# A change to a kernel

A Trainium2 kernel in raw Bass. Each change is traced through the code before it is run; then its result is given, and at the end why.

## The inputs

The reference program's inputs, by name, type and shape:

~~~text
x: float32 [32, 128, 2048]
cond_128: float32 [32, 128]
fside_S_0: float32 [128]
L0_cond_weight: float32 [128, 32, 9]
L0_cond_c_weight: float32 [128, 128]
L1_cond_W0: float32 [128, 128]
L1_cond_b0: float32 [128]
L1_cond_W1: float32 [128, 128]
L1_cond_b1: float32 [128]
L1_cond_W2: float32 [128, 8]
L1_cond_b2: float32 [8]
L1_cond_weight: float32 [8, 128, 128, 1]
L1_cond_bias_k: float32 [8, 128]
L2_cond_W0: float32 [128, 128]
L2_cond_b0: float32 [128]
L2_cond_W1: float32 [128, 128]
L2_cond_b1: float32 [128]
L2_cond_W2: float32 [128, 8]
L2_cond_b2: float32 [8]
L2_cond_weight: float32 [8, 128, 128, 1]
L2_cond_bias_k: float32 [8, 128]
L3_cond_weight: float32 [128, 32, 9]
L3_cond_c_weight: float32 [128, 128]
~~~

## The kernel

This version passes the check below. Parts that the changes do not touch are left out, as marked.

~~~python
from contextlib import ExitStack
import concourse.bass as bass
from concourse import mybir
F32 = mybir.dt.float32
F32R = mybir.dt.float32r
ALU = mybir.AluOpType
ACT = mybir.ActivationFunctionType
AX = mybir.AxisListType
N, C, L = 32, 128, 2048
G = 4
GC = C // G
TAPS, PAD = 9, 4
PH = C // GC
S = L // PH
SHIFTS = TAPS + PH - 1
TURNS = 3 * SHIFTS
K = 8
D = 128
DMA = 16
# ... lines 20 to 25 stand in the diff
        def sb(name, shape, dt=F32):
            return ctx.enter_context(nc.sbuf_tensor(name, shape, dt))
# ... lines 28 to 33 stand in the diff
        y_lo = sb("y_lo", [C, G, S], F32R)
        z_hi = sb("z_hi", [C, PH, S + 2], F32R)
        z_lo = sb("z_lo", [C, PH, S + 2], F32R)
        out_taps = sb("out_taps", [C, G, S])
        out_planes = sb("out_planes", [C, PH, S])
# ... lines 39 to 42 left out
        mix2_wT = sb("mix2_wT", [C, K, C])
# ... lines 44 to 50 left out
        att_tab = sb("att_tab", [C, N, ATT])
        agg = sb("agg", [C, 2, N])
        bias_tab = sb("bias_tab", [C, N, BIAS])
        ident = sb("ident", [C, C])
# ... lines 55 to 72 stand in the diff
        bias_k = [o1[0:K, 1576 + 128 * l:1704 + 128 * l] for l in range(2)]
        hid = [[o1[:, 1832 + 32 * (2 * l + m):1864 + 32 * (2 * l + m)] for m in range(2)] for l in range(2)]
        op = out_planes[:, :, :].rearrange("c p s -> c (p s)")
        ctx_in = [op[:, 288 + 128 * l:416 + 128 * l] for l in range(2)]
        cond_in = op[0:N, 0:128]
        mix2_in = out_taps[:, 0:G // 2, :].rearrange("o g (k i) -> o (g k) i", i=C)
        soft = sb("soft", [N, 64])
# ... lines 80 to 83 left out
        att_inv = [soft[:, 36 + l:37 + l] for l in range(2)]
        attT_sb = sb("attT_sb", [K, 2, N])
        spread = sb("spread", [N, N, 2 * K])
        ps = ctx.enter_context(nc.psum_tensor("ps", [C, 8, 512], F32))
# ... lines 88 to 97 stand in the diff
        bias_k_in = sem("bias_k_in")
        mix1_arrived = sem("mix1_arrived")
        mix2_arrived = sem("mix2_arrived")
# ... lines 101 to 106 stand in the diff
        taps_lo_done = [sem(f"taps_lo_done{l}") for l in range(2)]
        mlp_rows_in = sem("mlp_rows_in")
# ... lines 109 to 115 stand in the diff
        bias_tab_done = sem("bias_tab_done")
        hidden_psum = sem("hidden_psum")
        hidden_done = sem("hidden_done")
# ... lines 119 to 126 left out
        att_tab_done = sem("att_tab_done")
        agg_psum = sem("agg_psum")
        agg_done = sem("agg_done")
        mixed_psum = sem("mixed_psum")
        mixed_step = sem("mixed_step")
        mix2T_psum = sem("mix2T_psum")
        mix2T_done = sem("mix2T_done")
        halo_done = sem("halo_done")
# ... lines 135 to 140 stand in the diff
        y_hi_done = sem("y_hi_done")
        y_lo_done = sem("y_lo_done")
        mats_step = sem("mats_step")
        prod_done = sem("prod_done")
        prod_summed = sem("prod_summed")
# ... lines 146 to 150 left out
        z_lo_done = sem("z_lo_done")
# ... lines 152 to 160 left out
        def wait(eng, s, value):
            if not isinstance(value, int) or value > 0:
                eng.wait_ge(s, value)
        class Step:
            def __init__(self, half, parity):
                self.half, self.parity, self.i = half, parity, 2 * half + parity
            def has(self, d):
                return not isinstance(self.half, int) or 0 <= self.i + d < N
            def at(self, i):
                return isinstance(self.half, int) and self.i == i
            def par(self, d):
# ... lines 172 to 178 stand in the diff
        def prod_at(t, d):
            if t.at(-d):
                return ps[:, 6:7, 384:512]
            return ps[:, bank(t, d - 1):bank(t, d - 1) + G, 0:C]
        def planes(buf, s):
            return buf[:, PH * s.start:PH * s.stop].rearrange("c (s p) -> c p s", p=PH)
        def half(h):
            return slice(h * S // 2, (h + 1) * S // 2)
# ... lines 187 to 189 left out
        def rows(r):
            return slice(GC * r, GC * r + GC)
        @block.sync
# ... lines 193 to 199 stand in the diff
                sp.wait_ge(out_act, 2 * (b + 1))
                sp.wait_ge(out_dve, 2 * (b + 1))
                wait(sp, out_woven, b)
                for g in range(G):
                    sp.dma_start(out_planes[rows(g), :, :], out_taps[:, g, :])\
                      .then_inc(out_relaid, DMA)
            def store(t, d):
                b = t.i + d
                sp.wait_ge(out_woven, b + 1)
                sp.dma_start(out[b], out_sb[t.par(d)][:, :]).then_inc(out_stored[t.par(d)], DMA)
            def spread_mix_w(t, d):
                b = t.i + d
                sp.wait_ge(prod_hi_done, b + 1)
                sp.wait_ge(prod_lo_done, b + 1)
                wait(sp, mix_done, PH * (b - 1))
                for p in range(PH):
                    sp.dma_start(mix_w[t.par(d)][rows(p), :, :, :].rearrange("o g h z -> o g (h z)").bitcast(F32),
# ... lines 217 to 245 stand in the diff
                if g < 2:
                    sp.wait_ge(out_act, 2 * b + g + 1)
                else:
                    sp.wait_ge(out_dve, 2 * b + g - 1)
                if g == 0:
                    sp.wait_ge(out_woven, b)
                sp.dma_start(out_planes[rows(g), :, :], out_taps[:, g, :])\
                  .then_inc(last_relaid[g], DMA)
            for h in range(2):
                sp.wait_ge(last_woven[h], 1)
                sp.dma_start(out[b, :, h * L // 2:(h + 1) * L // 2], out_sb[b % 2][:, h * L // 2:(h + 1) * L // 2])\
                  .then_inc(out_stored[b % 2], DMA)
            sp.wait_ge(out_stored[0], DMA * (N // 2))
# ... lines 259 to 264 stand in the diff
                wait(pool, out_stored[t.par(d)], DMA * t.pair(d))
# ... lines 266 to 283 stand in the diff
                    pool.memset(w[:, TAPS:SHIFTS, :].bitcast(F32), 0.0).then_inc(taps_zeroed, 1)
# ... lines 285 to 309 stand in the diff
                    act.wait_ge(conv0_done, G * b + g + 1)
                    act.activation(y_hi[:, g, :], ps[:, bank(t, 0) + g, :], ACT.Identity,
                                   bias=bias_tab[:, b, g:g + 1]).then_inc(y_hi_done, 1)
            def high_z(t):
                b = t.i
                if t.at(0):
                    act.wait_ge(bias_tab_done, 3)
                for h in range(2):
                    act.wait_ge(mix_done, PH * b + 2 * h + 2)
                    k = bank(t, 0) + 2 * h
                    act.activation(z_hi[:, 2 * h:2 * h + 2, 1:S + 1], ps[:, k:k + 2, :], ACT.Identity,
                                   bias=bias_tab[:, b, 2 * G:BIAS]).then_inc(z_hi_done, 1)
            def evac_out(t, d):
                b = t.i + d
                wait(act, out_relaid, RELAY * b)
                for g in range(2):
                    act.wait_ge(conv3_done, G * b + g + 1)
                    act.activation(out_taps[:, g, :], ps[:, bank(t, d) + g, :], ACT.Identity,
                                   bias=bias_tab[:, b, G + g:G + g + 1]).then_inc(out_act, 1)
            def weave_last(h):
                s = slice(0, S // 2)
                act.activation(out_sb[1][:, 0:L // 2].rearrange("c (s p) -> c p s", p=PH), out_planes[:, :, s],
                               ACT.Copy).then_inc(last_woven[h], 1)
            def taps_high(l, p):
                act.wait_ge(taps_zeroed, 4 * (l + 1))
# ... lines 335 to 337 left out
            def gelus(m):
                act.wait_ge(hidden_psum, m + 1)
                for l in range(2):
                    act.activation(hid[l][m], ps[:, 6, 64 + 32 * (2 * m + l):96 + 32 * (2 * m + l)], ACT.Gelu,
# ... lines 342 to 411 stand in the diff
            act.wait_ge(out_stored[1], DMA * (N // 2 - 1))
            weave_last(0)
        @block.vector
        def _(dve):
# ... lines 416 to 422 stand in the diff
                for g in range(G):
                    dve.wait_ge(y_hi_done, G * b + g + 1)
                    dve.scalar_tensor_tensor(out=y_lo[:, g, :], in0=ps[:, bank(t, 0) + g, :],
                                             scalar=bias_tab[:, b, g:g + 1],
                                             in1=y_hi[:, g, :].bitcast(F32), op0=ALU.add, op1=ALU.subtract)\
                       .then_inc(y_lo_done, 1)
            def low_z(t):
                b = t.i
                for h in range(2):
                    dve.wait_ge(z_hi_done, 2 * b + h + 1)
                    k = bank(t, 0) + 2 * h
                    dve.scalar_tensor_tensor(out=z_lo[:, 2 * h:2 * h + 2, 1:S + 1], in0=ps[:, k:k + 2, :],
                                             scalar=bias_tab[:, b, 2 * G:BIAS],
                                             in1=z_hi[:, 2 * h:2 * h + 2, 1:S + 1].bitcast(F32),
                                             op0=ALU.add, op1=ALU.subtract).then_inc(z_lo_done, 1)
            def evac_out(t, d):
                b = t.i + d
                wait(dve, out_relaid, RELAY * b)
                for g in range(2, G):
                    dve.wait_ge(conv3_done, G * b + g + 1)
                    dve.tensor_scalar(out_taps[:, g, :], ps[:, bank(t, d) + g, :],
                                      bias_tab[:, b, G + g:G + g + 1], None, ALU.add).then_inc(out_dve, 1)
            def mix_matrices(t, d):
# ... lines 446 to 452 stand in the diff
                        if k:
                            dve.wait_ge(mats_step, 2 * K * b + 2 * (k - 1) + l + 1)
                        inputs = [w[:, k, :], (src if k else ident)[:, :]]
# ... lines 456 to 459 left out
                        dve.scalar_tensor_tensor(out=o, in0=inputs[0], scalar=att_tab[:, b, K * l + k:K * l + k + 1],
                                                 in1=inputs[1], op0=ALU.mult, op1=ALU.add).then_inc(mats_step, 1)
            def split_product(t, d):
                b = t.i + d
                dve.wait_ge(prod_done, G * (b + 1))
                wait(dve, mix_w_spread[t.par(d - 1)], RELAY * (t.pair(d - 1) + 1) if not (t.at(-d)) else 0)
                at = prod_at(t, d)
                dve.tensor_reduce(out=prod_sum[:, :], in_=at.rearrange("m r z -> m z r"), axis=AX.X, op=ALU.add)\
                   .then_inc(prod_summed, 1)
                dve.wait_ge(prod_summed, b + 1)
# ... lines 470 to 472 left out
                                  op=ALU.subtract)\
                   .then_inc(prod_lo_done, 1)
# ... lines 475 to 481 stand in the diff
            def taps_low(l, p):
                dve.wait_ge(taps_hi_done[l], p + 1)
                dve.tensor_tensor(out=phase_columns(taps_lo, l, p), in0=taps_raw[l][:, :, :],
                                  in1=phase_columns(taps_hi, l, p).bitcast(F32), op=ALU.subtract)\
# ... lines 486 to 540 stand in the diff
                dve.wait_ge(att_step, 2 * l + 1)
                dve.tensor_scalar(att[l], att_exp[l], att_inv[l], None, ALU.mult).then_inc(att_step, 1)
            dve.wait_ge(att_step, 4)
            dve.tensor_tensor(out=spread[:, :, :],
# ... lines 545 to 582 stand in the diff
            dve.wait_ge(out_stored[1], DMA * (N // 2 - 1))
            dve.tensor_copy(out_sb[1][:, L // 2:L].rearrange("c (s p) -> c p s", p=PH), out_planes[:, :, S // 2:S])\
               .then_inc(last_woven[1], 1)
        @block.tensor
        def _(pe):
            def conv_turns(first_bank, l, hi, lo, done, turns):
                for n in turns:
                    k, d = n // SHIFTS, n % SHIFTS
                    w, a = ((taps_hi[l], hi), (taps_lo[l], hi), (taps_hi[l], lo))[k]
                    for g in range(G):
                        tile = pe.matmul(ps[:, first_bank + g, :], w[rows(g), d, :],
                                         a[rows(g), d % PH, d // PH:d // PH + S], start=(n == 0), stop=(n == TURNS - 1))
                        if n == TURNS - 1:
                            tile.then_inc(done, 1)
            def conv0(t, turns=range(TURNS)):
# ... lines 598 to 603 stand in the diff
                    part = [n for n in turns if (n >= 2 * SHIFTS) == low]
                    if low and part and part[0] == 2 * SHIFTS:
                        pe.wait_ge(x_lo_done, b + 1)
                    conv_turns(bank(t, 0), 0, x_hi[t.par(0)], x_lo[t.par(0)], conv0_done, part)
            def conv3(t, d, turns=range(TURNS)):
# ... lines 609 to 614 stand in the diff
                pe.wait_ge(mats_step, 2 * K * (b + 1))
                at = prod_at(t, d)
                if t.at(-d):
# ... lines 618 to 623 stand in the diff
            def mix(t):
# ... lines 625 to 631 stand in the diff
                    for h, a in ((0, y_hi), (0, y_lo), (1, y_hi)):
                        for p in range(PH):
                            tile = pe.matmul(ps[:, bank(t, 0) + p, :], w[rows(p), g, h, :], a[rows(p), g, :],
# ... lines 635 to 639 left out
            def one(t):
# ... lines 641 to 647 left out
                if t.has(-1):
                    conv3(t, -1, range(mid, TURNS))
                if t.has(0):
# ... lines 651 to 677 stand in the diff
                if m == 0:
                    pe.wait_ge(condT_done, 1)
                else:
                    pe.wait_ge(hidden_done, 2)
                for l in range(2):
                    at = 64 + 32 * (2 * m + l)
                    last = pe.matmul(ps[:, 6, at:at + 32], mlp_w[l][m], condT if m == 0 else hid[l][0],
                                     start=True, stop=True)
                last.then_inc(hidden_psum, 1)
            def logits():
                pe.wait_ge(hidden_done, 4)
                pe.wait_ge(key_w_in, 2 * DMA)
                pe.wait_ge(key_b_in, 2 * DMA)
                for l in range(2):
                    o = ps[0:N, 6, 192 + K * l:192 + K * l + K]
                    pe.matmul(o, hid[l][1], key_w[l], start=True, stop=False)
                    last = pe.matmul(o, ones[0:1, 0:N], key_b[l], start=False, stop=True)
                last.then_inc(logits_psum, 1)
            zero, first = Step(0, 0), Step(0, 1)
# ... lines 697 to 751 stand in the diff
            for t in ALL[2 * LOOP[1]:]:
                one(t)
# ... lines 754 to 776 left out
~~~

## The check

Each version is built for the chip and then run in the instruction-level simulator with its race detector on. The run must end, and the outputs must be finite and agree with the reference within bounds. A version can fail by a data race, a semaphore race, a deadlock, NaN or inf, wrong values, a read of memory that it has not written, or a refusal by the build. The simulator fills memory that was never written with NaN and refuses most reads of bytes that still belong to an earlier tile.

## Change 1, to the kernel above

~~~diff
--- before.py
+++ after.py
@@ -20,6 +20,7 @@
 RELAY = G * DMA
 ATT = 2 * K
 BIAS = 2 * G + 1
+PLANED = 4
 def conditioned_residual_kernel(nc, x, cond, side, conv0_w, ctx0_w, mix1, mix2, conv3_w, ctx3_w, out):
     ctx = ExitStack()
     with ctx:
@@ -28,6 +29,7 @@
         def sem(name):
             return ctx.enter_context(nc.semaphore(name))
         x_in = [sb(f"x_in{i}", [C, L]) for i in range(2)]
+        x_planes = sb("x_planes", [C, PH, S])
         x_hi = [sb(f"x_hi{i}", [C, PH, S + 2], F32R) for i in range(2)]
         x_lo = [sb(f"x_lo{i}", [C, PH, S + 2], F32R) for i in range(2)]
         y_hi = sb("y_hi", [C, G, S], F32R)
@@ -55,18 +57,19 @@
         fold = sb("fold", [C, GC])
         ones = sb("ones", [GC, C])
         o0, o1 = out_sb[0], out_sb[1]
-        mlp_col = sb("mlp_col", [C, N + 4])
+        mlp_col = sb("mlp_col", [C, N + 5])
+        side_col = mlp_col[:, N + 4:N + 5]
         condT = mlp_col[:, 0:N]
         taps_raw = [sb(f"taps_raw{l}", [C, TAPS, GC]) for l in range(2)]
         conv_in = [o0[:, 288 * l:288 * l + GC * TAPS].rearrange("o (c k) -> o c k", k=TAPS) for l in range(2)]
-        side_groups = o0[0:G, 576:576 + GC]
-        side_steps = o0[0:GC, 608:608 + G * N].rearrange("o (g n) -> o g n", g=G)
-        repeat = [o0[0:GC, 736 + C * l:736 + C * l + C] for l in range(2)]
-        mixed_terms = o0[:, 1024:1024 + N * K].rearrange("c (n k) -> c n k", k=K)
+        columns = [o0[:, 576 + C * l:704 + C * l] for l in range(2)]
+        of_group = sb("of_group", [C, G])
+        ctxT = [o1[:, 512 * l:512 * l + C] for l in range(2)]
+        ctx_cols = [o1[:, 512 * l + C:512 * l + 2 * C].rearrange("c (g n) -> c g n", g=G) for l in range(2)]
+        mixed_terms = o0[:, 1024:1024 + N * K].rearrange("c (k n) -> c k n", k=K)
         mixed_sum = o0[:, 1280:1280 + N]
-        ctx_rep = [o1[:, 512 * l:512 * l + 512] for l in range(2)]
         mlp_w = [[o1[:, 1024 + 256 * l + 128 * m:1152 + 256 * l + 128 * m] for m in range(2)] for l in range(2)]
-        mlp_rows = out_planes[0:4, 0, 160:288]
+        mlp_rows = out_planes[0:5, 0, 160:288]
         mlp_b = [[mlp_col[:, N + 2 * l + m:N + 2 * l + m + 1] for m in range(2)] for l in range(2)]
         key_w = [o1[:, 1544 + K * l:1544 + K * l + K] for l in range(2)]
         key_b = [o1[0:1, 1560 + K * l:1560 + K * l + K] for l in range(2)]
@@ -88,10 +91,7 @@
         conv_w_in = [sem(f"conv_w_in{l}") for l in range(2)]
         ctx_w_in = [sem(f"ctx_w_in{l}") for l in range(2)]
         cond_arrived = sem("cond_arrived")
-        side_in = sem("side_in")
-        repeat_done = sem("repeat_done")
-        sideT_psum = sem("sideT_psum")
-        side_steps_done = sem("side_steps_done")
+        columns_done = sem("columns_done")
         hidden_w_in = [sem(f"hidden_w_in{m}") for m in range(2)]
         key_w_in = sem("key_w_in")
         key_b_in = sem("key_b_in")
@@ -101,6 +101,7 @@
         ident_step = sem("ident_step")
         bias_tab_zeroed = sem("bias_tab_zeroed")
         fold_done = sem("fold_done")
+        of_group_done = sem("of_group_done")
         taps_zeroed = sem("taps_zeroed")
         taps_raw_step = [sem(f"taps_raw_step{l}") for l in range(2)]
         taps_hi_done = [sem(f"taps_hi_done{l}") for l in range(2)]
@@ -109,7 +110,9 @@
         condT_psum = sem("condT_psum")
         condT_done = sem("condT_done")
         ctxT_psum = sem("ctxT_psum")
-        ctx_rep_done = sem("ctx_rep_done")
+        ctxT_done = sem("ctxT_done")
+        ctx_psum = sem("ctx_psum")
+        ctx_cols_done = sem("ctx_cols_done")
         gelu_tables = sem("gelu_tables")
         exp_tables = sem("exp_tables")
         bias_psum = sem("bias_psum")
@@ -135,6 +138,7 @@
         x0_halves = [sem(f"x0_half{h}") for h in range(2)]
         x0_high = sem("x0_high")
         x_loaded = [sem(f"x_loaded{i}") for i in range(2)]
+        x_planed = sem("x_planed")
         x_hi_done = sem("x_hi_done")
         x_lo_done = sem("x_lo_done")
         conv0_done = sem("conv0_done")
@@ -172,7 +176,7 @@
                 return (self.parity + d) % 2
             def pair(self, d):
                 return self.half + (self.parity + d) // 2
-        LOOP = (1, (N - 4) // 2)
+        LOOP = (2, (N - 4) // 2)
         ALL = [Step(i // 2, i % 2) for i in range(N + 1)]
         def bank(t, d):
             return G * t.par(d)
@@ -193,7 +197,10 @@
         def _(sp):
             def load_x(t, d):
                 b = t.i + d
-                wait(sp, x_lo_done, b - 1)
+                if isinstance(b, int) and b - 2 < PLANED:
+                    wait(sp, x_lo_done, b - 1)
+                else:
+                    sp.wait_ge(x_planed, b - 1 - PLANED)
                 sp.dma_start(x_in[t.par(d)][:, :], x[b]).then_inc(x_loaded[t.par(d)], DMA)
             def relay_out(t, d):
                 b = t.i + d
@@ -217,29 +224,43 @@
                                  prod[:, :, :].rearrange("m h z -> m (h z)").bitcast(F32))\
                       .then_inc(mix_w_spread[t.par(d)], DMA)
             def one(t):
-                if t.has(-2) and not t.at(N + 1):
+                if t.has(-2):
                     relay_out(t, -2)
-                if t.has(-2) and not t.at(N + 1):
+                if t.has(4):
+                    load_x(t, 4)
+                if t.has(-2):
                     store(t, -2)
                 if t.has(1):
                     spread_mix_w(t, 1)
-                if t.has(4):
-                    load_x(t, 4)
-            sp.dma_start(conv_in[0], conv0_w).then_inc(conv_w_in[0], DMA)
+            def early(t):
+                if t.has(-2):
+                    relay_out(t, -2)
+                    store(t, -2)
+                spread_mix_w(t, 1)
+                load_x(t, 3)
             for h in range(2):
                 sp.dma_start(x_in[0][:, h * L // 2:(h + 1) * L // 2], x[0, :, h * L // 2:(h + 1) * L // 2])\
                   .then_inc(x0_halves[h], DMA)
+            for l, m in enumerate((mix1, mix2)):
+                sp.dma_start(mlp_w[l][0], m[0]).then_inc(hidden_w_in[0], DMA)
+            sp.dma_start(mlp_rows[4:5, :], side.rearrange("(a c) -> a c", a=1)).then_inc(mlp_rows_in, DMA)
+            for l, m in enumerate((mix1, mix2)):
+                sp.dma_start(mlp_w[l][1], m[2]).then_inc(hidden_w_in[1], DMA)
+            for l, w in enumerate((ctx0_w, ctx3_w)):
+                sp.dma_start(ctx_in[l], w).then_inc(ctx_w_in[l], DMA)
             sp.dma_start(conv_in[1], conv3_w).then_inc(conv_w_in[1], DMA)
-            sp.dma_start(x_in[1][:, :], x[1]).then_inc(x_loaded[1], DMA)
             sp.dma_start(mix2_in, mix2[6].rearrange("k o i -> o k i")).then_inc(mix2_arrived, DMA)
             sp.dma_start(mix1_w[:, :, :], mix1[6].rearrange("k o i -> o k i")).then_inc(mix1_arrived, DMA)
+            sp.dma_start(x_in[1][:, :], x[1]).then_inc(x_loaded[1], DMA)
             zero = Step(0, 0)
             load_x(zero, 2)
             spread_mix_w(zero, 0)
+            load_x(zero, 3)
             spread_mix_w(zero, 1)
-            load_x(zero, 3)
-            load_x(zero, 4)
-            for t in ALL[1:]:
+            for t in ALL[1:PLANED]:
+                early(t)
+            load_x(ALL[PLANED - 1], 4)
+            for t in ALL[PLANED:]:
                 one(t)
             b = N - 1
             for g in range(G):
@@ -259,6 +280,12 @@
             sp.wait_ge(out_stored[1], DMA * (N // 2 + 1))
         @block.gpsimd
         def _(pool):
+            def plane_x(t, d):
+                b = t.i + d
+                pool.wait_ge(x_loaded[t.par(d)], DMA * (t.pair(d) + t.par(d)))
+                pool.wait_ge(x_lo_done, b)
+                pool.wait_ge(x_hi_done, b)
+                pool.tensor_copy(x_planes[:, :, :], planes(x_in[t.par(d)], slice(0, S))).then_inc(x_planed, 1)
             def weave_out(t, d):
                 b = t.i + d
                 pool.wait_ge(out_relaid, RELAY * (b + 1))
@@ -266,18 +293,20 @@
                 pool.tensor_copy(out_sb[t.par(d)][:, :].rearrange("c (s p) -> c p s", p=PH), out_planes[:, :, :])\
                     .then_inc(out_woven, 1)
             def one(t):
-                if t.has(-2) and not t.at(N + 1):
+                if t.has(2):
+                    plane_x(t, 2)
+                if t.has(-2):
                     weave_out(t, -2)
+            def early(t):
+                if t.has(-2):
+                    weave_out(t, -2)
+                if t.i + 2 >= PLANED:
+                    plane_x(t, 2)
             pool.memset(ident[:, :], 0.0).then_inc(ident_step, 1)
             pool.wait_ge(ident_step, 1)
             pool.affine_select(out=ident[:, :], in_=ident[:, :], compare_op=ALU.not_equal, fill=1.0, base=0,
                                pattern=[[-1, C]], channel_multiplier=1).then_inc(ident_step, 1)
             pool.memset(ones[:, :], 1.0).then_inc(ident_step, 1)
-            pool.memset(fold[:, :], 0.0).then_inc(fold_done, 1)
-            for g in range(G):
-                pool.wait_ge(fold_done, g + 1)
-                pool.affine_select(out=fold[:, :], in_=fold[:, :], compare_op=ALU.not_equal, fill=1.0, base=-GC * g,
-                                   pattern=[[-1, GC]], channel_multiplier=1).then_inc(fold_done, 1)
             for l in range(2):
                 for w in (taps_hi[l], taps_lo[l]):
                     pool.memset(w[:, 0:PH - 1, :].bitcast(F32), 0.0).then_inc(taps_zeroed, 1)
@@ -285,25 +314,36 @@
                 if l == 0:
                     for buf in x_hi + x_lo + [z_hi, z_lo]:
                         pool.memset(buf[:, :, 0:S + 2:S + 1].bitcast(F32), 0.0).then_inc(halo_done, 1)
-            pool.wait_ge(ident_step, 2)
-            unit = ident[0:GC, 0:GC]
-            pool.tensor_copy(repeat[0].rearrange("r (p o) -> r p o", p=PH),
-                             unit.rearrange("r (a o) -> r a o", a=1).to_broadcast([GC, PH, GC])).then_inc(repeat_done, 1)
-            pool.tensor_copy(repeat[1].rearrange("r (o p) -> r o p", p=PH),
-                             unit.rearrange("r (o a) -> r o a", a=1).to_broadcast([GC, GC, PH])).then_inc(repeat_done, 1)
+                    for n, m in enumerate((mix1, mix2)):
+                        pool.dma_start(key_w[n], m[4]).then_inc(key_w_in, DMA)
+                        pool.dma_start(key_b[n], m[5].rearrange("(a k) -> a k", a=1)).then_inc(key_b_in, DMA)
+            pool.wait_ge(fold_done, 1)
+            pool.tensor_copy(columns[0].rearrange("c (p o) -> c p o", p=PH),
+                             fold[:, :].rearrange("c (a o) -> c a o", a=1).to_broadcast([C, PH, GC]))\
+                .then_inc(columns_done, 1)
+            pool.tensor_copy(columns[1].rearrange("c (o p) -> c o p", p=PH),
+                             fold[:, :].rearrange("c (o a) -> c o a", a=1).to_broadcast([C, GC, PH]))\
+                .then_inc(columns_done, 1)
             pool.memset(bias_tab[:, :, :], 0.0).then_inc(bias_tab_zeroed, 1)
             for l, m in enumerate((mix1, mix2)):
                 pool.dma_start(bias_k[l], m[7]).then_inc(bias_k_in, DMA)
-            for t in ALL:
+            for t in ALL[1:PLANED]:
+                early(t)
+            for t in ALL[PLANED:]:
                 one(t)
         HALOS = 6
         @block.scalar
         def _(act):
             def high_x(t, d):
                 b, p = t.i + d, t.par(d)
-                act.wait_ge(x_loaded[p], DMA * (t.pair(d) + p))
+                if isinstance(b, int) and b < PLANED:
+                    act.wait_ge(x_loaded[p], DMA * (t.pair(d) + p))
+                    src = planes(x_in[p], slice(0, S))
+                else:
+                    act.wait_ge(x_planed, b + 1 - PLANED)
+                    src = x_planes[:, :, :]
                 wait(act, conv0_done, G * (b - 1))
-                act.activation(x_hi[p][:, :, 1:S + 1], planes(x_in[p], slice(0, S)), ACT.Copy).then_inc(x_hi_done, 1)
+                act.activation(x_hi[p][:, :, 1:S + 1], src, ACT.Copy).then_inc(x_hi_done, 1)
             def high_y(t):
                 b = t.i
                 for g in range(G):
@@ -342,70 +382,58 @@
                                    bias=mlp_b[l][m]).then_inc(hidden_done, 1)
             def mix2_transposed(h):
                 act.wait_ge(mix2T_psum, h + 1)
-                act.activation(mix2_wT[:, 4 * h:4 * h + 4, :].rearrange("i k o -> i (k o)"), ps[:, 4, :],
+                act.activation(mix2_wT[:, 4 * h:4 * h + 4, :].rearrange("i k o -> i (k o)"), ps[:, 4 + h, :],
                                ACT.Copy).then_inc(mix2T_done, 1)
             def one(t):
-                if t.has(0) and not t.at(1):
+                if t.has(0):
                     high_y(t)
-                if t.has(2) and not t.at(1):
+                if t.has(2):
                     high_x(t, 2)
                 if t.has(-1):
                     evac_out(t, -1)
-                if t.at(1):
-                    high_x(t, 2)
                 if t.has(0):
                     high_z(t)
+            def early(t):
+                high_y(t)
+                evac_out(t, -1)
+                high_z(t)
+                high_x(t, 2)
+            act.dma_start(conv_in[0], conv0_w).then_inc(conv_w_in[0], DMA)
             act.dma_start(cond_in, cond).then_inc(cond_arrived, DMA)
             for l, m in enumerate((mix1, mix2)):
                 for n in range(2):
                     act.dma_start(mlp_rows[2 * l + n:2 * l + n + 1, :], m[1 + 2 * n].rearrange("(a c) -> a c", a=1))\
                        .then_inc(mlp_rows_in, DMA)
-            for l, m in enumerate((mix1, mix2)):
-                act.dma_start(mlp_w[l][0], m[0]).then_inc(hidden_w_in[0], DMA)
             act.wait_ge(ident_step, 3)
             act.activation(soft[0:1, 40:41], ones[0:1, 0:1], ACT.Gelu).then_inc(gelu_tables, 1)
-            for l, m in enumerate((mix1, mix2)):
-                act.dma_start(mlp_w[l][1], m[2]).then_inc(hidden_w_in[1], DMA)
             for p in range(PH):
                 taps_high(0, p)
-            for l, m in enumerate((mix1, mix2)):
-                act.dma_start(key_w[l], m[4]).then_inc(key_w_in, DMA)
-                act.dma_start(key_b[l], m[5].rearrange("(a k) -> a k", a=1)).then_inc(key_b_in, DMA)
-            def high_x0(h):
-                act.wait_ge(x0_halves[h], DMA)
-                act.activation(x_hi[0][:, :, 1 + half(h).start:1 + half(h).stop], planes(x_in[0], half(h)), ACT.Copy)\
-                   .then_inc((x0_high, x_hi_done)[h], 1)
             act.wait_ge(halo_done, HALOS)
-            high_x0(0)
-            act.dma_start(side_groups, side.rearrange("(g o) -> g o", g=G)).then_inc(side_in, DMA)
-            for l, w in enumerate((ctx0_w, ctx3_w)):
-                act.dma_start(ctx_in[l], w).then_inc(ctx_w_in[l], DMA)
-            high_x0(1)
+            act.wait_ge(x0_halves[0], DMA)
+            act.activation(x_hi[0][:, :, 1:1 + S // 2], planes(x_in[0], half(0)), ACT.Copy).then_inc(x0_high, 1)
             gelus(0)
+            gelus(1)
+            act.activation(soft[0:1, 41:42], ones[0:1, 0:1], ACT.Exp).then_inc(exp_tables, 1)
             for p in range(PH):
                 taps_high(1, p)
-            gelus(1)
-            act.activation(soft[0:1, 41:42], ones[0:1, 0:1], ACT.Exp).then_inc(exp_tables, 1)
             act.wait_ge(max_done, 2)
             for l in range(2):
                 act.activation(att_exp[l], ps[0:N, 6, 192 + K * l:192 + K * l + K], ACT.Exp,
                                bias=att_max[l], accum_out=att_sum[l]).then_inc(exp_done, 1)
+            mix2_transposed(0)
+            mix2_transposed(1)
             act.wait_ge(ctxT_psum, 2)
             for l in range(2):
-                rep = ctx_rep[l].rearrange(("d (g q o) -> d g q o", "d (g o q) -> d g q o")[l], g=G, q=PH)
-                for q in range(PH):
-                    act.activation(rep[:, :, q, :], ps[:, 7, 128 * l:128 * l + 128].rearrange("d (g o) -> d g o", g=G),
-                                   ACT.Copy).then_inc(ctx_rep_done, 1)
-            mix2_transposed(0)
-            mix2_transposed(1)
+                act.activation(ctxT[l], ps[:, 7, 128 * l:128 * l + 128], ACT.Copy).then_inc(ctxT_done, 1)
             zero = Step(0, 0)
             high_x(zero, 1)
             act.wait_ge(bias_tab_done, 2)
             high_y(zero)
+            high_x(zero, 2)
             high_z(zero)
-            high_y(Step(0, 1))
-            high_x(zero, 2)
-            for t in ALL[1:]:
+            for t in ALL[1:PLANED]:
+                early(t)
+            for t in ALL[PLANED:]:
                 one(t)
             for g in range(G):
                 act.wait_ge(last_relaid[g], DMA)
@@ -416,7 +444,9 @@
             def low_x(t, d):
                 b, p = t.i + d, t.par(d)
                 dve.wait_ge(x_hi_done, b + 1)
-                dve.tensor_tensor(out=x_lo[p][:, :, 1:S + 1], in0=planes(x_in[p], slice(0, S)),
+                direct = isinstance(b, int) and b < PLANED
+                dve.tensor_tensor(out=x_lo[p][:, :, 1:S + 1],
+                                  in0=planes(x_in[p], slice(0, S)) if direct else x_planes[:, :, :],
                                   in1=x_hi[p][:, :, 1:S + 1].bitcast(F32), op=ALU.subtract).then_inc(x_lo_done, 1)
             def low_y(t):
                 b = t.i
@@ -446,7 +476,7 @@
                 b = t.i + d
                 wait(dve, prod_done, G * b)
                 for k in range(K):
-                    if b == 0:
+                    if t.at(-d):
                         dve.wait_ge(mix2T_done, 1 + k // 4)
                     for l, (w, mat, acc) in enumerate(((mix1_w, mat1, acc1), (mix2_wT, mat2T, acc2))):
                         src, dst = (acc, mat) if k % 2 else (mat, acc)
@@ -475,7 +505,7 @@
             def turn_taps(l):
                 dve.wait_ge(conv_w_in[l], DMA)
                 dve.transpose(taps_raw[l][:, :, :], conv_in[l].rearrange("o c t -> o t c")).then_inc(taps_raw_step[l], 1)
-                dve.wait_ge(fold_done, 1 + G)
+                dve.wait_ge(fold_done, 1)
                 dve.wait_ge(taps_raw_step[l], 1)
                 dve.tensor_tensor(out=taps_raw[l][:, PAD, :], in0=taps_raw[l][:, PAD, :], in1=fold[:, :], op=ALU.add)\
                    .then_inc(taps_raw_step[l], 1)
@@ -486,55 +516,71 @@
                    .then_inc(taps_lo_done[l], 1)
             def bias_table(l):
                 dve.tensor_copy(bias_tab[:, :, G * l:G * l + G],
-                                ps[:, 7, 256 + 128 * l:384 + 128 * l].rearrange("c (g n) -> c n g", g=G))\
+                                ps[:, 7, 128 * l:128 * l + 128].rearrange("c (g n) -> c n g", g=G))\
                    .then_inc(bias_tab_done, 1)
             def one(t):
-                if t.at(1):
-                    low_y(t)
                 if t.has(1):
                     mix_matrices(t, 1)
-                if t.has(0) and not t.at(1):
+                if t.has(0):
                     low_y(t)
                 if t.has(1):
                     split_product(t, 1)
-                if t.has(2) and not t.at(1):
+                if t.has(2):
                     low_x(t, 2)
                 if t.has(-1):
                     evac_out(t, -1)
-                if t.at(1):
-                    low_x(t, 1)
                 if t.has(0):
                     low_z(t)
+            def early(t):
                 if t.at(1):
-                    low_x(t, 2)
+                    low_y(t)
+                mix_matrices(t, 1)
+                if not t.at(1):
+                    low_y(t)
+                split_product(t, 1)
+                if t.at(1):
+                    evac_out(t, -1)
+                low_x(t, 1)
+                if not t.at(1):
+                    evac_out(t, -1)
+                low_z(t)
             def low_x0(h):
-                dve.wait_ge(halo_done, HALOS)
-                dve.wait_ge((x0_high, x_hi_done)[h], 1)
                 s = slice(1 + half(h).start, 1 + half(h).stop)
                 last = dve.tensor_tensor(out=x_lo[0][:, :, s], in0=planes(x_in[0], half(h)),
                                          in1=x_hi[0][:, :, s].bitcast(F32), op=ALU.subtract)
                 if h == 1:
                     last.then_inc(x_lo_done, 1)
+            def ctx_columns(l):
+                dve.scalar_tensor_tensor(
+                    out=ctx_cols[l],
+                    in0=ps[:, 7, 256 + N * l:256 + N * l + N].rearrange("c (a n) -> c a n", a=1).to_broadcast([C, G, N]),
+                    scalar=side_col,
+                    in1=of_group[:, :].rearrange("c (g a) -> c g a", a=1).to_broadcast([C, G, N]),
+                    op0=ALU.add, op1=ALU.mult).then_inc(ctx_cols_done, 1)
             zero = Step(0, 0)
+            dve.wait_ge(ident_step, 2)
+            dve.tensor_reduce(out=fold[:, :], in_=ident[:, :].rearrange("c (g o) -> c o g", g=G), axis=AX.X, op=ALU.add)\
+               .then_inc(fold_done, 1)
+            dve.tensor_reduce(out=of_group[:, :], in_=ident[:, :].rearrange("c (g o) -> c g o", g=G), axis=AX.X,
+                              op=ALU.add).then_inc(of_group_done, 1)
             turn_taps(0)
+            dve.wait_ge(condT_psum, 2)
+            dve.tensor_copy(mlp_col[:, :], ps[:, 6, 0:N + 5]).then_inc(condT_done, 1)
+            dve.wait_ge(halo_done, HALOS)
+            dve.wait_ge(x0_halves[1], DMA)
+            dve.tensor_copy(x_hi[0][:, :, 1 + S // 2:1 + S], planes(x_in[0], half(1))).then_inc(x_hi_done, 1)
             dve.wait_ge(taps_zeroed, 4)
             for p in range(PH):
                 taps_low(0, p)
-            dve.wait_ge(condT_psum, 2)
-            dve.tensor_copy(mlp_col[:, :], ps[:, 6, 0:N + 4]).then_inc(condT_done, 1)
+            dve.wait_ge(x0_high, 1)
             low_x0(0)
             turn_taps(1)
+            dve.wait_ge(x_hi_done, 1)
             low_x0(1)
-            dve.wait_ge(taps_zeroed, 8)
-            for p in range(PH):
-                taps_low(1, p)
             dve.wait_ge(logits_psum, 1)
             for l in range(2):
                 dve.tensor_reduce(out=att_max[l], in_=ps[0:N, 6, 192 + K * l:192 + K * l + K], axis=AX.X, op=ALU.max,
                                   negate=True).then_inc(max_done, 1)
-            dve.wait_ge(sideT_psum, 1)
-            dve.tensor_copy(side_steps, ps[0:GC, 5, 0:G].rearrange("o (g a) -> o g a", a=1)
-                            .to_broadcast([GC, G, N])).then_inc(side_steps_done, 1)
             for l in range(2):
                 dve.wait_ge(exp_done, l + 1)
                 dve.reciprocal(att_inv[l], att_sum[l]).then_inc(att_step, 1)
@@ -545,38 +591,47 @@
                               in0=soft[:, 16:32].rearrange("n (a k) -> n a k", a=1).to_broadcast([N, N, 2 * K]),
                               in1=ident[0:N, 0:N].rearrange("n (m a) -> n m a", a=1).to_broadcast([N, N, 2 * K]),
                               op=ALU.mult).then_inc(spread_done, 1)
+            dve.wait_ge(taps_zeroed, 8)
+            for p in range(PH):
+                taps_low(1, p)
             dve.wait_ge(attT_psum, 1)
             dve.tensor_copy(attT_sb[:, :, :], ps[0:K, 6, 256:320].rearrange("k (l n) -> k l n", l=2))\
                .then_inc(attT_done, 1)
             dve.wait_ge(att_tab_psum, 1)
-            dve.tensor_copy(att_tab[:, :, :], ps[:, 5, :].rearrange("c (n k) -> c n k", n=N)).then_inc(att_tab_done, 1)
+            dve.tensor_copy(att_tab[:, :, :], ps[:, 4, :].rearrange("c (n k) -> c n k", n=N)).then_inc(att_tab_done, 1)
+            dve.wait_ge(ctx_psum, 1)
+            dve.wait_ge(condT_done, 1)
+            dve.wait_ge(of_group_done, 1)
+            ctx_columns(0)
+            ctx_columns(1)
             dve.wait_ge(att_tab_done, 1)
             dve.wait_ge(mix1_arrived, DMA)
             mix_matrices(zero, 0)
             dve.wait_ge(agg_psum, 1)
             dve.tensor_copy(agg[:, :, :], ps[:, 6, 320:384].rearrange("c (l n) -> c l n", l=2)).then_inc(agg_done, 1)
+            dve.wait_ge(agg_done, 1)
+            dve.tensor_tensor(out=mixed_terms, in0=agg[:, 0:1, :].to_broadcast([C, K, N]),
+                              in1=att_tab[:, :, K:2 * K].rearrange("c n k -> c k n"), op=ALU.mult).then_inc(mixed_step, 1)
+            split_product(zero, 0)
             dve.wait_ge(bias_psum, 1)
             dve.wait_ge(bias_tab_zeroed, 1)
             bias_table(0)
             bias_table(1)
+            dve.tensor_tensor(out=mixed_sum, in0=agg[:, 0, :], in1=agg[:, 1, :], op=ALU.add).then_inc(mixed_step, 1)
+            dve.wait_ge(mixed_step, 2)
             dve.wait_ge(mixed_psum, 1)
-            dve.tensor_tensor(out=mixed_terms, in0=ps[:, 4, 0:N * K].rearrange("c (k n) -> c n k", k=K),
-                              in1=att_tab[:, :, K:2 * K], op=ALU.mult).then_inc(mixed_step, 1)
-            split_product(zero, 0)
-            dve.wait_ge(mixed_step, 1)
-            dve.tensor_reduce(out=mixed_sum, in_=mixed_terms, axis=AX.X, op=ALU.add).then_inc(mixed_step, 1)
-            dve.wait_ge(agg_done, 1)
-            for l in range(2):
-                dve.wait_ge(mixed_step, 2 + l)
-                dve.tensor_tensor(out=mixed_sum if l == 0 else bias_tab[:, 0:N, 2 * G], in0=mixed_sum,
-                                  in1=agg[:, l, :], op=ALU.add).then_inc(mixed_step if l == 0 else bias_tab_done, 1)
-            mix_matrices(zero, 1)
+            dve.tensor_tensor(out=bias_tab[:, 0:N, 2 * G], in0=ps[:, 5, 0:N], in1=mixed_sum, op=ALU.add)\
+               .then_inc(bias_tab_done, 1)
+            low_x(zero, 1)
             dve.wait_ge(bias_tab_done, 3)
             low_y(zero)
+            mix_matrices(zero, 1)
+            low_z(zero)
             split_product(zero, 1)
-            low_x(zero, 1)
-            low_z(zero)
-            for t in ALL[1:]:
+            for t in ALL[1:PLANED]:
+                early(t)
+            low_x(ALL[PLANED - 1], 2)
+            for t in ALL[PLANED:]:
                 one(t)
             for g in range(G):
                 dve.wait_ge(last_relaid[g], DMA)
@@ -598,6 +653,8 @@
                 b = t.i
                 if turns[0] == 0:
                     pe.wait_ge(x_hi_done, b + 1)
+                    if t.at(0):
+                        pe.wait_ge(x0_high, 1)
                     wait(pe, out_act, 2 * (b - 1))
                     wait(pe, out_dve, 2 * (b - 1))
                 for low in (False, True):
@@ -609,6 +666,8 @@
                 b = t.i + d
                 if turns[0] == 0:
                     pe.wait_ge(z_lo_done, 2 * (b + 1))
+                    if t.at(1):
+                        pe.wait_ge(prod_summed, 2)
                 conv_turns(bank(t, d), 1, z_hi, z_lo, conv3_done, turns)
             def product(t, d):
                 b = t.i + d
@@ -618,6 +677,8 @@
                     pe.matmul(at[:, 0, :], mat1[:, :], mat2T[:, :], start=True, stop=True).then_inc(prod_done, G)
                 else:
                     pe.wait_ge(y_lo_done, G * b)
+                    if t.at(0):
+                        pe.wait_ge(z_lo_done, 2)
                     for r in range(G):
                         pe.matmul(at[:, r, :], mat1[rows(r), :], mat2T[rows(r), :], start=True, stop=True)\
                           .then_inc(prod_done, 1)
@@ -625,7 +686,7 @@
                 b, w = t.i, mix_w[t.par(0)]
                 pe.wait_ge(y_lo_done, G * (b + 1))
                 pe.wait_ge(mix_w_spread[t.par(0)], RELAY * (t.half + 1))
-                if t.has(1):
+                if t.has(1) and not t.at(0):
                     pe.wait_ge(prod_summed, b + 2)
                 n = 0
                 for g in range(G):
@@ -651,27 +712,27 @@
                     mix(t)
             def mix2_transposes(h):
                 pe.wait_ge(mix2_arrived, DMA)
-                wait(pe, mix2T_done, h)
                 for k in range(4):
-                    last = pe.transpose(ps[:, 4, 128 * k:128 * k + 128], mix2_in[:, 4 * h + k, :], ident[:, :])
+                    last = pe.transpose(ps[:, 4 + h, 128 * k:128 * k + 128], mix2_in[:, 4 * h + k, :], ident[:, :])
                 last.then_inc(mix2T_psum, 1)
             def mixed_bias():
-                pe.wait_ge(agg_done, 1)
+                pe.wait_ge(mixed_step, 1)
                 pe.wait_ge(mix2T_done, 2)
                 for k in range(K):
-                    last = pe.matmul(ps[:, 4, N * k:N * k + N], mix2_wT[:, k, :], agg[:, 0, :], start=True, stop=True)
+                    last = pe.matmul(ps[:, 5, 0:N], mix2_wT[:, k, :], mixed_terms[:, k, :], start=(k == 0),
+                                     stop=(k == K - 1))
                 last.then_inc(mixed_psum, 1)
+            def contexts():
+                pe.wait_ge(ctxT_done, 2)
+                for l in range(2):
+                    last = pe.matmul(ps[:, 7, 256 + N * l:256 + N * l + N], ctxT[l], condT, start=True, stop=True)
+                last.then_inc(ctx_psum, 1)
             def conv_biases():
-                pe.wait_ge(ctx_rep_done, 2 * PH)
-                pe.wait_ge(repeat_done, 2)
-                pe.wait_ge(side_steps_done, 1)
+                pe.wait_ge(ctx_cols_done, 2)
+                pe.wait_ge(columns_done, 2)
                 for l in range(2):
-                    pe.matmul(ps[:, 7, 256 + 128 * l:384 + 128 * l], repeat[l],
-                              side_steps.rearrange("o g n -> o (g n)"), start=True, stop=False)
-                    for g in range(G):
-                        o = ps[:, 7, 256 + 128 * l + N * g:256 + 128 * l + N * g + N]
-                        last = pe.matmul(o, ctx_rep[l][:, 128 * g:128 * g + 128], condT, start=False,
-                                         stop=(g == G - 1))
+                    last = pe.matmul(ps[:, 7, 128 * l:128 * l + 128], columns[l],
+                                     ctx_cols[l].rearrange("c g n -> c (g n)"), start=True, stop=True)
                 last.then_inc(bias_psum, 1)
             def hidden(m):
                 pe.wait_ge(hidden_w_in[m], 2 * DMA)
@@ -697,55 +758,55 @@
             pe.wait_ge(ident_step, 3)
             pe.wait_ge(cond_arrived, DMA)
             pe.transpose(ps[:, 6, 0:N], cond_in, ident[0:N, 0:N]).then_inc(condT_psum, 1)
-            pe.wait_ge(mlp_rows_in, 4 * DMA)
-            pe.transpose(ps[:, 6, N:N + 4], mlp_rows, ident[0:4, 0:4]).then_inc(condT_psum, 1)
+            pe.wait_ge(mlp_rows_in, 5 * DMA)
+            pe.transpose(ps[:, 6, N:N + 5], mlp_rows, ident[0:5, 0:5]).then_inc(condT_psum, 1)
             hidden(0)
             pe.wait_ge(taps_hi_done[0], PH)
-            conv0(zero, range(4))
+            conv0(zero, range(3))
             hidden(1)
-            conv0(zero, range(4, 9))
+            conv0(zero, range(3, 8))
             logits()
-            pe.wait_ge(side_in, DMA)
-            pe.transpose(ps[0:GC, 5, 0:G], side_groups, ident[0:G, 0:G]).then_inc(sideT_psum, 1)
+            conv0(zero, range(8, SHIFTS))
             for l in range(2):
                 pe.wait_ge(ctx_w_in[l], DMA)
-                pe.transpose(ps[:, 7, 128 * l:128 * l + 128], ctx_in[l], ident[:, :]).then_inc(ctxT_psum, 1)
-            conv0(zero, range(9, SHIFTS))
+                last = pe.transpose(ps[:, 7, 128 * l:128 * l + 128], ctx_in[l], ident[:, :])
+            last.then_inc(ctxT_psum, 2)
+            mix2_transposes(0)
             pe.wait_ge(taps_lo_done[0], PH)
             conv0(zero, range(SHIFTS, 16))
-            mix2_transposes(0)
             pe.wait_ge(att_step, 4)
             for l in range(2):
                 last = pe.transpose(ps[0:K, 6, 256 + N * l:256 + N * l + N], att[l], ident[0:N, 0:N])
             last.then_inc(attT_psum, 1)
             pe.wait_ge(spread_done, 1)
-            pe.wait_ge(side_steps_done, 1)
-            pe.matmul(ps[:, 5, :], ones[0:N, :], spread[:, :, :].rearrange("n m k -> n (m k)"), start=True, stop=True)\
+            pe.wait_ge(mix2T_done, 1)
+            pe.matmul(ps[:, 4, :], ones[0:N, :], spread[:, :, :].rearrange("n m k -> n (m k)"), start=True, stop=True)\
               .then_inc(att_tab_psum, 1)
+            mix2_transposes(1)
             conv0(zero, range(16, 20))
-            mix2_transposes(1)
-            conv0(zero, range(20, 24))
+            contexts()
             pe.wait_ge(attT_done, 1)
             pe.wait_ge(bias_k_in, 2 * DMA)
             for l in range(2):
                 last = pe.matmul(ps[:, 6, 320 + N * l:320 + N * l + N], bias_k[l], attT_sb[:, l, :], start=True,
                                  stop=True)
             last.then_inc(agg_psum, 1)
+            conv0(zero, range(20, 28))
             conv_biases()
-            conv0(zero, range(24, 32))
-            mixed_bias()
+            conv0(zero, range(28, 32))
+            pe.wait_ge(agg_done, 1)
             product(zero, 0)
             conv0(zero, range(32, TURNS))
-            pe.wait_ge(bias_tab_done, 2)
-            pe.wait_ge(mixed_step, 1)
+            mixed_bias()
+            pe.wait_ge(bias_tab_done, 3)
             pe.wait_ge(prod_summed, 1)
-            conv0(first, range(20))
+            conv0(first, range(22))
+            mix(zero)
+            conv0(first, range(22, TURNS))
             product(zero, 1)
-            conv0(first, range(20, 2 * SHIFTS))
-            mix(zero)
-            conv0(first, range(2 * SHIFTS, TURNS))
             pe.wait_ge(taps_lo_done[1], PH)
-            one(first)
+            for t in ALL[1:2 * LOOP[0]]:
+                one(t)
             with pe.Fori(LOOP[0], LOOP[1]) as half:
                 one(Step(half, 0))
                 one(Step(half, 1))
~~~

### Trace

1. Inventory in diff order.
- PLANED = 4; new `x_planes` (8192 B per partition), `side_col`, `columns`, `of_group`, `ctxT`, `ctx_cols`; `mixed_terms` becomes k-major; `mlp_rows` has 5 rows.
- Semaphores: `columns_done`, `of_group_done`, `ctxT_done`, `ctx_psum`, `ctx_cols_done` and `x_planed` are added; the side and repeat ones go.
- LOOP starts at 2; every engine but PE gains `early`.
- Sync: `load_x` waits on `x_planed` from b=6; prologue DMAs are reordered.
- Pool: `plane_x`, `columns`, key DMAs; the fold build leaves.
- Act: high_x source, prologue order, mix2T bank 4+h, `ctxT`.
- DVE: fold and `of_group` reduces, half of x_hi[0], `ctx_columns`, mixed bias, new order.
- PE: banks 4 to 7 reused in a new order; mix(zero) moves before product(zero,1).

2. Space and overlays. Growth is about 8.2 KiB; the printed large buffers plus estimates of the unseen ones come to roughly 180 KiB, well under 208. In o0: conv_in 0:576, columns 576:832, mixed_terms 1024:1280, mixed_sum 1280:1312. In o1: ctxT 0:128 and 512:640, ctx_cols 128:256 and 640:768, mlp_w from 1024, key_w from 1544. No overlap. PSUM bank 6 holds columns 0:37, below 64.

3. Is fold the same matrix? The reduce over g of ident[c, 32g+o] is 1 where c%32==o. `of_group` reduces over o and gives c//32==g. DVE waits `ident_step` 2, after affine_select. `turn_taps` waits `fold_done` 1, and so does Pool. Equivalent.

4. Conv bias algebra. ctxT[d,o] against condT gives [o,n]; `op0=ALU.add` with side_col, then mult by of_group, gives (ctx+side) in group g only. columns[0][c,(p,o)]=fold[c,o], so row 32p+o of group g gets channel 32g+o, as the former repeat did; columns[1] does it for (o,p). side_col is row 4 of mlp_rows, with five increments for `mlp_rows_in, 5 * DMA`. Operands are one PSUM input, one SBUF input and an SBUF scalar: legal on VectorE.

5. Mixed bias algebra. att_tab is equal in all partitions, so scaling agg by it before the matmul is the same sum. k=0 has start, k=7 stop, alone in bank 5. mixed_sum = agg0+agg1 is waited by `mixed_step` 2. Matches the former sum.

6. Can prologue banks collide? The Trainium skill's PSUM page makes any two engines in one bank and quadrant at once an error.
- Bank 4: mix2T(0), Act reads, PE waits `mix2T_done` 1, att_tab, DVE reads.
- Bank 5: mix2T(1), then mixed_bias after `mix2T_done` 2.
- Bank 7: ctxT transposes with one +2 on the last; contexts waits `ctxT_done` 2; conv_biases waits `ctx_cols_done` 2.
- Bank 6: attT follows `att_step` 4, agg follows `attT_done`, product(0) follows `agg_done`.
- conv0(first) takes banks 4–7 after `bias_tab_done` 3 and `prod_summed` 1; on DVE those follow the att_tab and agg copies. All closed.

7. Could `x_hi_done` be met by the wrong increment? DVE makes the first (half 1 of image 0), Act the second in high_x(zero,1). Act passes `max_done` 2 first, which DVE issues after its own wait for `x_hi_done` 1; `logits_psum` also puts PE's wait for 1 earlier. Half 0 is covered by `x0_high`, waited by both PE and DVE before low_x0(0). No ambiguity remains.

8. Prologue cycle? Act: gelus, exp, mix2T(0), mix2T(1), ctxT. PE issues mix2_transposes(1) after att_tab, which needs `spread_done` and `mix2T_done` 1; DVE reaches spread from `exp_done`, earlier on Act. contexts comes after, needing ctxT_done. DVE then waits attT, att_tab and ctx_psum, each issued by PE in that order before it needs agg. PE's conv_biases needs columns, for which Pool waits only fold. product(0) needs mats_step 16, issued by DVE before it waits agg_psum. No cycle.

9. mix(zero) now precedes product(zero,1), both in banks 0–3. mix waits `y_lo_done` 4, so both readers of conv0(0) are done. product waits `z_lo_done` 2; z_lo follows z_hi, so both readers of the mix are done. conv3 of image 0 waits `prod_summed` 2 at t=1. DVE order is low_x(1), low_y(0), matrices(1), low_z(0), split(1); Act supplies z_hi after high_x(2), which needs load 2 (x_lo_done 1) and conv0_done 4. Is y_hi overwritten early by high_y(1)? It waits conv0_done 5 and up, from turn 35, issued after mix(zero); the TensorE page states that MATMULs complete in program order. Closed.

10. `x_planes` lifetime. Image b gives x_planed = b-3; high_x waits b+1-4 = b-3. plane_x(b) waits `x_lo_done` b and `x_hi_done` b, so both readers of b-1 are done. First b=4: x_loaded[0] 32 (loads 2 and 4). b=5: 48 (1, 3, 5). Pool runs b=4,5 in early(2),(3), then t+2: none skipped.

11. x_in reuse. load 4 and 5 wait x_lo_done 3 and 4. load 6 waits x_planed 1, image 4's copy; load 8 waits 3, image 6. Images from 4 up are read from x_in only by Pool. Last load 31 waits 26 = image 29. Correct.

12. Early steps. Act ends early(t) with high_x(t+2); DVE does low_x(t+1): images 2, 3, 4, then low_x(5) extra, then one(4) does 6. Sync loads 4, 5, 6, then 7, then t+4. At sync t=3: relay(1) needs out_woven 1 from Pool's early(2); spread(4) needs split(4), which depends on no later load. load 7 needs plane(5), needing low_x(4), placed before evac(2). At t=4, load 8 needs plane(6), needing x_lo_done 6 = low_x(5), which follows evac(2), needing relay(1), already issued. No cycle.

13. Middle trip t: load(t+4) needs Pool's plane(t+2), needing low_x(t+1) from step t-1 and load(t+2) from step t-2. Act's high_x(t+2) also waits conv0_done 4(t+1). Weave(t-2) comes after on Pool and store(t-2) after on sync; nothing closes a ring. Last t=32: relay(30), weave(30), evac(31), then the tail.

14. PE's `one` is partly left out; the printed calls fit conv0(first) being skipped at t=1, as it was with `one(first)`. Steps 1–3 are unrolled before Fori starts at t=4. No load lies in Fori, and its `has` and `at` cases stay valid.

15. Weighing: no failure found. The riskiest new access is Pool's rewrite of the single `x_planes` under Act's and DVE's reads, closed by `pool.wait_ge(x_lo_done, b)` and `pool.wait_ge(x_hi_done, b)`. Next is product(zero,1) over banks 0–3, closed by `pe.wait_ge(z_lo_done, 2)`. The forecast is a pass, with some risk left in the unseen PE lines.

Verdict before the run: it passes the check (chance of passing: 82 in 100).

### Result

The version passed the check.

## Why change 1 passed

A near version failed with a data race:

~~~text
PsumBankConflict: PSUM bank conflict (core 0): PE WRITE(ps) and the earlier DVE READ(ps) both use PSUM bank 6, partitions 0-31, and nothing orders them: the earlier instruction is DVE instruction #46 and engine PE is only synchronized with DVE instructions through #45.
Prior Instruction I-1677 : DVE TensorCopy wait:S[agg_psum]>=1 out=[dt.float32@agg_set:[[64, 128], [1, 64]]] in=[dt.float32@ps_set+3392:[[4096, 128], [1, 64]]]  update:S[agg_done]++1
[cut]
~~~

From that version to this one:

~~~diff
--- before.py
+++ after.py
@@ -795,4 +795,5 @@
             conv_biases()
             conv0(zero, range(28, 32))
+            pe.wait_ge(agg_done, 1)
             product(zero, 0)
             conv0(zero, range(32, TURNS))
~~~

The tightest place is the first product. `product(zero, 0)` writes `ps[:, 6:7, 384:512]`, while DVE copies `ps[:, 6, 320:384]` into `agg`. The columns differ but the bank is the same, and the message's rule is that two engines using one bank and quadrant must be ordered; the Trainium skill's page on PSUM gives the same rule.

In the passing kernel before the change, `mixed_bias()` stood ahead of `product(zero, 0)` and began with `pe.wait_ge(agg_done, 1)`. The change moves it behind the product and makes it wait on `mixed_step`. A separate `pe.wait_ge(agg_done, 1)` in front of the product replaces that cover.

The near version lacks exactly this line. Its message names the pair: the PE write and the DVE `TensorCopy` at offset 3392 = 6·512 + 320, 64 columns wide, updating `agg_done`. PE was synchronized only through DVE instruction #45, and the copy is #46. The other waits cannot reach it: `ctx_cols_done` 2 and `mats_step` 16 are both raised by DVE instructions issued before the copy.

On a chip. No chip run of this version is shown, and a pass in the simulator leaves that open.

The trace in hindsight. Step 6 decided it: "product(0) follows `agg_done`" closes the access that the near version breaks, though without quoting the line or saying that the old cover had moved with `mixed_bias`. Step 15 ranked `x_planes` as riskiest; the near run failed in bank 6 instead, on the access that step 6 had covered.

Step 2 is false in one number: "about 8.2 KiB". The printed growth is 8192 + 16 + 4 = 8212 bytes, 8.02 KiB. Its "roughly 180 KiB" is a guess over unseen buffers. Step 14 rests on the left-out lines of PE's `one`. The pass settles both for the simulator: the kernel fits, and the run shows no fault at t=1.

To carry over. When a block that begins with a semaphore wait is moved behind another PE write or has its wait changed, check whether that wait also ordered the write against another engine's read elsewhere in the same PSUM bank, even at disjoint columns.
